# A change to a kernel

A Trainium2 kernel in raw Bass. Each change is traced through the code before it is run; then its result is given, and at the end why.

## The inputs

From the reference program:

~~~python
kernel_name = 'mk_sandwich_d2_jaxref_r8_576b14'
~~~

The reference program's inputs, by name, type and shape:

~~~text
L0_attn_x: float32 [8, 512, 128]
L0_attn_Wq: float32 [4, 128, 128]
L0_attn_bq: float32 [4, 128]
L0_attn_Wk: float32 [4, 128, 128]
L0_attn_bk: float32 [4, 128]
L0_attn_Wv: float32 [4, 128, 128]
L0_attn_bv: float32 [4, 128]
L0_attn_Wo: float32 [4, 128, 128]
L0_attn_bo: float32 [4, 128]
L0_attn_ln1_s: float32 [4, 128]
L0_attn_ln1_b: float32 [4, 128]
L0_attn_W1: float32 [4, 128, 512]
L0_attn_b1: float32 [4, 512]
L0_attn_W2: float32 [4, 512, 128]
L0_attn_b2: float32 [4, 128]
L0_attn_ln2_s: float32 [4, 128]
L0_attn_ln2_b: float32 [4, 128]
L0_ffn_ln_gamma: float32 [128]
L0_ffn_ln_beta: float32 [128]
L0_ffn_fc1_q: int32 [128, 512]
L0_ffn_fc1_scales: float32 [1, 512]
L0_ffn_fc1_bias: float32 [512]
L0_ffn_fc2_q: int32 [512, 128]
L0_ffn_fc2_scales: float32 [4, 128]
L0_ffn_fc2_bias: float32 [128]
L1_attn_W_r: float32 [128, 128]
L1_attn_W_i: float32 [128, 128]
L1_attn_lambd: float32 [128]
L1_ffn_w_gate: float32 [352, 128]
L1_ffn_w_up: float32 [352, 128]
L1_ffn_w_down: float32 [128, 352]
~~~

## The kernel

This version passes the check below. Parts that the changes do not touch are left out, as marked.

~~~python
from contextlib import ExitStack
import concourse.bass as bass
from concourse import mybir
ALU = mybir.AluOpType
ACT = mybir.ActivationFunctionType
AX = mybir.AxisListType
F32 = mybir.dt.float32
F32R = mybir.dt.float32r
I32 = mybir.dt.int32
ds = bass.ds
P = 128
NB = 8
S = 512
C = S // P
BLOCKS = 4
FF = 512
K = FF // P
INNER = 352
JW = [128, 128, 96]
QB = 16
XB = P // QB
HB = INNER // QB
EPS_IN, EPS = 1e-6, 1e-5
QSTEPS = 9
A_BQ, A_BK, A_BV, A_COLS = 384, 385, 386, 387
B_W1, B_W2 = P, P + FF
B_BO, B_S1, B_C1, B_B1, B_B2, B_S2, B_C2, B_COLS = 1152, 1153, 1154, 1155, 1159, 1160, 1161, 1162
LN_BLOCKS = NB
PAIRS = NB // 2
LN_FFN = 0
LN_SCAN = LN_FFN + 4 * PAIRS
LN_OUT = NB + 2 * NB * BLOCKS
def sandwich(nc, x, wa, wb, wri, vecs, q1, q2, s1, s2, b2, wgu, wd, out):
    with ExitStack() as ctx:
        def sb(name, shape, dt=F32):
            return ctx.enter_context(nc.sbuf_tensor(name, shape, dt))
        def sem(name):
            return ctx.enter_context(nc.semaphore(name))
        res = sb("res", [P, NB * S])
        xT = sb("xT", [P, NB * S])
# ... lines 41 to 78 left out
        prs2 = sb("prs2", [P, 2, 2 * C])
# ... lines 80 to 90 left out
        n2 = sb("n2", [P, S])
        cp = [sb(f"cp{p}", [P, S]) for p in range(2)]
        nrm = [n1, r2]
        attn, asum = [a1, cp[0]], [r1, cp[1]]
        nrd = [x1T[0], x1T[1]]
        xn1 = [sb(f"xn1_{p}", [P, S]) for p in range(2)]
# ... lines 97 to 109 left out
        hqT = [fS, a1, r1]
        nmr = sb("nmr", [P, 2, C])
        amax = sb("amax", [P, C * HB])
        scl = [sb(f"scl{p}", [P, C * HB]) for p in range(2)]
        sinv = sb("sinv", [P, C * HB])
        qx = sb("qx", [P, C * INNER])
        qm = [sb("qm", [P, C * INNER]), vT[:, 0:C * INNER]]
        qt = [sb("qt", [P, C * INNER]), vT[:, C * INNER:2 * C * INNER]]
        qmx, qtx = xnb, rr
        bank = [ctx.enter_context(nc.psum_tensor(f"bank{n}", [P, S], F32)) for n in range(8)]
        names = """waits_passed wa_in wb_in wri_in vec_in ffn_in fp4_in out_sent
            ident_ready const_ready zero_ready
            stats_read stats_ready var_ready rstd_ready norm_done r_turned x_turned xT_ready
            wri_turned wri_ready
            bias1_ready bias_ready k_done q_done v_done kneg_done qneg_done kexp_done qexp_done
            qround_done k_ready qkv_used log_done inv_done vT_ready
            wo_done g1_done g2_done h_done hg_done f_done fg_done sum1_done sum2_done x1_ready w1h_ready w1l_ready x1h_ready x1l_ready
            w1f_step pstats_read pstats_ready pvar_ready prstd_ready prs2_step
            x4_copied a_turned a_normed a_added xn1_ready xh_ready h_turned hT_ready silu_done z_done
            xnb_done rr_done d_normed d_added e_normed e_turned
            ri_done tr_done gates_done ix_done lam_step lamx_step decay_done square_done e2_done root_done drive_done scan_done
            s_turned s_normed s_added x_turned2 xq_ready
            wquant_step wq_sub wq_turned wq_ready x_normed quant_step quant_half quant_sub quant_done
            g_done sg_done hb_done t_turned t_ready o_done o_normed o_added nmr_step xh_copied""".split()
        s = {n: sem(n) for n in names}
        x_in = [sem(f"x_in{b}") for b in range(NB)]
        def tok(ap):
            return ap.rearrange("p (c d) -> p c d", c=C)
        def row(t, b):
            return t[:, ds(b * S, S)]
        def wait(eng, name, value):
            eng.wait_ge(s[name], value)
            eng.sem_inc(s["waits_passed"], 1)
        def blocked(t, blocks):
            return t[:, 0:blocks * QB].rearrange("p (n e) -> p n e", e=QB)
        def spread(t, blocks):
            return t[:, 0:blocks].unsqueeze(2).broadcast_to([P, blocks, QB])
        block = ctx.enter_context(nc.Block())
        @block.sync
        def _(sp):
            for b in range(NB):
                sp.dma_start(tok(row(res, b)), x[b].rearrange("(c p) d -> p c d", p=P)).then_inc(x_in[b], 16)
                if b == 1:
                    sp.dma_start(wri_sb[:], wri).then_inc(s["wri_in"], 16)
# ... lines 154 to 166 left out
            sp.dma_start(wd_sb[:], wd).then_inc(s["fp4_in"], 16)
            with sp.Fori(1, BLOCKS) as i:
                sp.wait_ge(s["vT_ready"], i * NB)
                sp.dma_start(wa_sb[:], wa[ds(i, 1)].rearrange("o p n -> (o p) n")).then_inc(s["wa_in"], 16)
                sp.wait_ge(s["xT_ready"], i * NB + NB)
                sp.dma_start(wb_sb[:], wb[ds(i, 1)].rearrange("o p n -> (o p) n")).then_inc(s["wb_in"], 16)
            with sp.Fori(0, NB) as b:
                sp.wait_ge(s["o_added"], b + 1)
                sp.dma_start(out[ds(b, 1)].rearrange("o (c p) d -> p (o c) d", p=P),
                             tok(row(res, b))).then_inc(s["out_sent"], 16)
            sp.wait_ge(s["out_sent"], 16 * NB)
        @block.gpsimd
        def _(pool):
# ... lines 180 to 188 left out
            def inv_std(n, slot, eps):
                wait(pool, "stats_ready", n + 1)
                pool.tensor_scalar(ve[:, slot, :], mv[:, slot, :, 1], eps, None, ALU.add).then_inc(s["var_ready"], 1)
                pool.wait_ge(s["var_ready"], n + 1)
                pool.tensor_tensor(rstd[:, slot, :], ve[:, slot, :], nhalf, ALU.pow).then_inc(s["rstd_ready"], 1)
            def inv_std2(m, g):
                wait(pool, "pstats_ready", m + 1)
                pool.tensor_scalar(pve[:, g, :], pmv[:, g, :, 1], EPS, None, ALU.add).then_inc(s["pvar_ready"], 1)
                pool.wait_ge(s["pvar_ready"], m + 1)
                pool.tensor_tensor(prs[:, g, :], pve[:, g, :], nhalf2[:], ALU.pow).then_inc(s["prstd_ready"], 1)
            def add_to_res(done, signal, src, b):
                wait(pool, done, b + 1)
                pool.tensor_tensor(row(res, b), row(res, b), src[:], ALU.add).then_inc(s[signal], 1)
            with pool.Fori(0, NB // 2) as it:
                for p in range(2):
                    inv_std(2 * it + p, p, EPS)
# ... lines 205 to 212 left out
            def sum1(t, b, par):
                wait(pool, "g2_done", t + 1)
                pool.tensor_tensor(asum[par][:], attn[par][:], row(xT, b), ALU.add).then_inc(s["sum1_done"], 1)
            def sum2(t, par):
                pool.wait_ge(s["fg_done"], t + 1)
                pool.tensor_tensor(r2[:], fS[:], x1T[par][:], ALU.add).then_inc(s["sum2_done"], 1)
            with pool.Fori(0, BLOCKS) as i:
                t0, n0 = i * NB, i * (2 * NB) + LN_BLOCKS
                w1 = wb_sb[:, B_W1:B_W1 + FF]
# ... lines 222 to 227 left out
                inv_std(n0, 1, EPS_IN)
                def step(b, par, ln, prev=True, nxt=True, nxt2=True):
                    if prev:
                        sum2(t0 + b - 1, 1 - par)
                    if nxt:
                        inv_std(ln, 1, EPS_IN)
                    if nxt2:
                        sum1(t0 + b + 2, b + 2, par)
                    if prev:
                        inv_std(ln + int(nxt), 0, EPS_IN)
                step(0, 0, n0 + 1, prev=False)
                with pool.Fori(0, NB // 2 - 2) as j:
                    for u in range(2):
                        step(j * 2 + 1 + u, (1 + u) % 2, n0 + j * 4 + 2 + 2 * u)
                step(NB - 3, 1, n0 + 2 * NB - 6)
                step(NB - 2, 0, n0 + 2 * NB - 4, nxt2=False)
                step(NB - 1, 1, n0 + 2 * NB - 2, nxt=False, nxt2=False)
                sum2(t0 + NB - 1, 1)
                inv_std(n0 + 2 * NB - 1, 0, EPS_IN)
            def norm_of_norm(m, j):
                own = [0]
                def step(ins):
                    own[0] += 1
                    ins.then_inc(s["prs2_step"], 1)
                    wait(pool, "prs2_step", j * 4 + own[0])
                pool.wait_ge(s["prstd_ready"], m + 1)
                step(pool.tensor_tensor(prs2[:, 0, :], prs[:, 0, :], prs[:, 0, :], ALU.mult))
                step(pool.tensor_tensor(prs2[:, 0, :], prs2[:, 0, :], pmv[:, 0, :, 1], ALU.mult))
                step(pool.tensor_scalar(prs2[:, 0, :], prs2[:, 0, :], EPS, None, ALU.add))
                pool.tensor_tensor(prs2[:, 0, :], prs2[:, 0, :], nhalf2[:], ALU.pow).then_inc(s["prs2_step"], 1)
            def ffn_step(j, m, nxt=True, prev=True, body=True):
                if body:
                    for p in range(2):
                        pool.wait_ge(s["xn1_ready"], j * 2 + (p + 1))
                        if prev:
                            pool.wait_ge(s["rr_done"], j * 2 + (p - 1))
                        pool.tensor_tensor(tok(xnb[p][:]), tok(xn1[p][:]),
                                           b2h[:].unsqueeze(1).broadcast_to([P, C, P]), ALU.add)\
                            .then_inc(s["xnb_done"], 1)
                if nxt:
                    inv_std2(m, 0)
                if prev:
                    inv_std2(m + int(nxt), 1)
                if nxt:
                    for p in range(2):
                        add_to_res("a_normed", "a_added", nrm[p], j * 2 + (2 + p))
                if prev:
                    for p in range(2):
                        add_to_res("d_normed", "d_added", nrd[p], j * 2 + (p - 2))
                m = m + int(nxt) + int(prev)
                if nxt:
                    inv_std2(m, 0)
                    norm_of_norm(m, j + 1)
                if prev:
                    inv_std2(m + int(nxt), 1)
            ffn_step(-1, LN_FFN, prev=False, body=False)
            ffn_step(0, LN_FFN + 2, prev=False)
            with pool.Fori(1, PAIRS - 1) as j:
                ffn_step(j, j * 4 + LN_FFN)
            ffn_step(PAIRS - 1, LN_FFN + 4 * PAIRS - 4, nxt=False)
            ffn_step(PAIRS, LN_FFN + 4 * PAIRS - 2, nxt=False, body=False)
            def minus_mean(m, jx):
                pool.wait_ge(s["prstd_ready"], m + 1)
                pool.tensor_tensor(prs2[:, 1, :], prs[:, 1, :], pmv[:, 1, :, 0], ALU.mult)\
                    .then_inc(s["prs2_step"], 1)
                wait(pool, "prs2_step", jx * 2 + (4 * PAIRS + 1))
                pool.tensor_scalar(prs2[:, 1, :], prs2[:, 1, :], -1.0, None, ALU.mult).then_inc(s["prs2_step"], 1)
            def quant_tail(q, m, t, scale, dst, blocks):
                w = blocks * QB
                pool.wait_ge(s["quant_half"], q + 1)
                pool.tensor_tensor(t[:, 0:w], t[:, 0:w], m[:, 0:w], ALU.subtract)\
                    .then_inc(s["quant_sub"], 1)
                pool.wait_ge(s["quant_sub"], q + 1)
                pool.tensor_tensor(dst, blocked(t, blocks), spread(scale, blocks), ALU.mult)\
                    .then_inc(s["quant_done"], 1)
            with pool.Fori(0, NB) as b:
                wait(pool, "decay_done", b + 1)
                pool.tensor_tensor(row(rT, b), row(vT, b), row(vT, b), ALU.mult).then_inc(s["square_done"], 1)
            def scan_step(j, m, prev=True, body=True):
                if body:
                    inv_std2(m, 0)
                if prev:
                    inv_std2(m + int(body), 1)
                    minus_mean(m + int(body), j - 1)
                if body:
                    for p in range(2):
                        add_to_res("s_normed", "s_added", nrm[p], j * 2 + p)
                if prev:
                    for p in range(2):
                        quant_tail(j * 2 + (p - 2), qmx[p], qtx[p], scl[p], blocked(xh[p], C * XB), C * XB)
            scan_step(0, LN_SCAN, prev=False)
            with pool.Fori(1, PAIRS) as j:
                scan_step(j, j * 2 + (LN_SCAN - 1))
            scan_step(PAIRS, LN_SCAN + 2 * PAIRS - 1, body=False)
            def out_norm(b, par):
                n = b + LN_OUT
                inv_std(n, par, EPS)
                pool.wait_ge(s["rstd_ready"], n + 1)
                pool.tensor_tensor(nmr[:, par, :], rstd[:, par, :], mv[:, par, :, 0], ALU.mult)\
                    .then_inc(s["nmr_step"], 1)
                wait(pool, "nmr_step", b * 2 + 1)
                pool.tensor_scalar(nmr[:, par, :], nmr[:, par, :], -1.0, None, ALU.mult).then_inc(s["nmr_step"], 1)
                add_to_res("o_normed", "o_added", nrm[par], b)
            def fp4_step(b, par, prev=True):
                quant_tail(b + NB, qm[par], qt[par], scl[par], hq[par].rearrange("p c (n e) -> p (c n) e", e=QB),
                           C * HB)
                if prev:
                    out_norm(b - 1, 1 - par)
            fp4_step(0, 0, prev=False)
            with pool.Fori(0, NB // 2 - 1) as j:
                for u in range(2):
                    fp4_step(j * 2 + (1 + u), 1 - u)
# ... lines 340 to 342 left out
        def _(act):
            act.wait_ge(s["wri_turned"], 1)
            act.activation(wriT[:].rearrange("p w d -> p (w d)"), bank[0][:, 0:2 * P], ACT.Identity)\
               .then_inc(s["wri_ready"], 1)
            with act.Fori(0, NB // 2) as it:
                for p in range(2):
                    wait(act, "x_turned", it * 2 + p + 1)
                    act.activation(row(xT, it * 2 + p), bank[6 + p][:], ACT.Identity).then_inc(s["xT_ready"], 1)
            act.wait_ge(s["const_ready"], 3)
            act.preload_act_table_set("natural_log_exp_and_others")
            with act.Fori(0, BLOCKS) as i:
# ... lines 354 to 376 left out
                exps(0, 0, True, False)
                with act.Fori(0, NB // 2 - 1) as j:
                    for u in range(2):
                        exps(j * 2 + 1 + u, (1 + u) % 2, True, True)
# ... lines 381 to 384 left out
                def gelu_a(b, par):
                    act.wait_ge(s["wo_done"], t0 + b + 1)
                    act.activation(attn[par][:], bank[0][:], ACT.Gelu_apprx_tanh, bias=wb_sb[:, B_BO:B_BO + 1])\
                       .then_inc(s["g1_done"], 1)
                def gelu_b(b, par):
                    act.wait_ge(s["g1_done"], t0 + b + 1)
                    act.activation(attn[par][:], attn[par][:], ACT.Gelu_apprx_tanh).then_inc(s["g2_done"], 1)
                def gelu_h(b, c):
                    act.wait_ge(s["h_done"], (t0 + b) * 4 + (c + 1))
                    act.activation(hS[c % 2][:], bank[1 + c % 2][:], ACT.Gelu_apprx_tanh,
                                   bias=wb_sb[:, B_B1 + c:B_B1 + c + 1]).then_inc(s["hg_done"], 1)
                def gelu_f(b):
                    act.wait_ge(s["f_done"], t0 + b + 1)
                    act.activation(fS[:], bank[3][:], ACT.Gelu_apprx_tanh, bias=wb_sb[:, B_B2:B_B2 + 1])\
                       .then_inc(s["fg_done"], 1)
                def scale1(n, par):
                    act.wait_ge(s["x_turned"], n + 1)
                    act.activation(x1T[par][:], bank[5][:], ACT.Identity, bias=wb_sb[:, B_C1:B_C1 + 1],
                                   scale=wb_sb[:, B_S1:B_S1 + 1]).then_inc(s["x1_ready"], 1)
                    act.activation(x1h[par][:], bank[5][:], ACT.Identity, bias=wb_sb[:, B_C1:B_C1 + 1],
                                   scale=wb_sb[:, B_S1:B_S1 + 1]).then_inc(s["x1h_ready"], 1)
                def scale2(n, b):
                    wait(act, "x_turned", n + 1)
                    act.activation(row(xT, b), bank[7][:], ACT.Identity, bias=wb_sb[:, B_C2:B_C2 + 1],
                                   scale=wb_sb[:, B_S2:B_S2 + 1]).then_inc(s["xT_ready"], 1)
                def step(b, par, ln, prev=True, prev2=True, nxt=True, nxt2=True):
                    if prev:
                        gelu_f(b - 1)
                    gelu_h(b, 0)
                    gelu_h(b, 1)
                    if nxt2:
                        gelu_a(b + 2, par)
                        gelu_b(b + 2, par)
                    if prev2:
                        scale2(ln - 1, b - 2)
                    gelu_h(b, 2)
                    if nxt:
                        scale1(ln, 1 - par)
                    gelu_h(b, 3)
                for b in range(2):
                    gelu_a(b, b)
                    gelu_b(b, b)
                scale1(n0, 0)
                step(0, 0, n0 + 1, prev=False, prev2=False)
                step(1, 1, n0 + 2, prev2=False)
                with act.Fori(1, NB // 2 - 1) as j:
                    for u in range(2):
                        step(j * 2 + u, u, n0 + j * 4 + 2 * u)
                step(NB - 2, 0, n0 + 2 * NB - 4, nxt2=False)
                step(NB - 1, 1, n0 + 2 * NB - 2, nxt=False, nxt2=False)
                gelu_f(NB - 1)
                act.preload_act_table_set("natural_log_exp_and_others")
                scale2(n0 + 2 * NB - 2, NB - 2)
                scale2(n0 + 2 * NB - 1, NB - 1)
            act.preload_act_table_set("silu_and_others")
            act.wait_ge(s["vec_in"], 16)
            act.wait_ge(s["xT_ready"], NB + NB * BLOCKS)
            def copy_x4(j):
                for p in range(2):
                    act.activation(cp[p][:], row(xT, j * 2 + p), ACT.Identity).then_inc(s["x4_copied"], 1)
            def renorm(j):
                act.wait_ge(s["prs2_step"], j * 4 + 4)
                for p in range(2):
                    act.wait_ge(s["xn1_ready"], j * 2 + (p + 1))
                    for c in range(C):
                        k = p * C + c
                        last = act.activation(xh[p][:, c * P:(c + 1) * P], xn1[p][:, c * P:(c + 1) * P],
                                              ACT.Identity, scale=prs2[:, 0, k:k + 1])
                    last.then_inc(s["xh_ready"], 1)
            def scale_h(j):
                for p in range(2):
                    act.wait_ge(s["h_turned"], j * 2 + (p + 1))
                    act.activation(hT[p][:], bank[6 + p][:], ACT.Identity, bias=vec_sb[:, 1:2],
                                   scale=vec_sb[:, 0:1]).then_inc(s["hT_ready"], 1)
            def copy_xT(j):
                for p in range(2):
                    wait(act, "e_turned", j * 2 + (p + 1))
                    act.activation(row(xT, j * 2 + p), bank[6 + p][:], ACT.Identity).then_inc(s["xT_ready"], 1)
            def ffn_step(j, nxt=True, prev=True):
                if nxt:
                    copy_x4(j + 1)
                for p in range(2):
                    for k in range(K):
                        act.wait_ge(s["h_done"], j * 8 + (4 * NB * BLOCKS + 4 * p + k + 1))
                        act.activation(y[p][:, k, :], bank[k % 2][:], ACT.Silu,
                                       bias=vec_sb[:, 2 + k:3 + k]).then_inc(s["silu_done"], 1)
                if prev:
                    copy_xT(j - 1)
                if nxt:
                    renorm(j + 1)
                    scale_h(j + 1)
            copy_x4(0)
            renorm(0)
            scale_h(0)
            ffn_step(0, prev=False)
            with act.Fori(1, PAIRS - 1) as j:
                ffn_step(j)
            ffn_step(PAIRS - 1, nxt=False)
            copy_xT(PAIRS - 1)
            act.preload_act_table_set("natural_log_exp_and_others")
            act.activation(lam[:, 0:1], vec_sb[:, 6:7], ACT.Abs).then_inc(s["lam_step"], 1)
            act.wait_ge(s["lam_step"], 1)
            act.activation(lam[:, 1:2], lam[:, 0:1], ACT.Exp, scale=-1.0).then_inc(s["lam_step"], 1)
            act.wait_ge(s["lam_step"], 2)
            act.activation(lam[:, 2:3], lam[:, 1:2], ACT.Ln, bias=1.0).then_inc(s["lam_step"], 1)
            act.preload_act_table_set("exp_and_others")
            act.wait_ge(s["lamx_step"], 8)
            def gate(b):
                for g, t in enumerate((rT, iT)):
                    wait(act, "ri_done", b * 2 + (g + 1))
                    act.activation(row(t, b), bank[2 * (b % 2) + g][:], ACT.Tanh, scale=0.5)\
                       .then_inc(s["gates_done"], 1)
            def decay(b):
                act.wait_ge(s["gates_done"], 2 * b + 2)
                act.activation(row(vT, b), row(rT, b), ACT.Exp, bias=lam[:, 6:7], scale=lam[:, 6:7])\
                   .then_inc(s["decay_done"], 1)
            for b in range(NB + 1):
# ... lines 502 to 506 left out
            for b in range(NB):
                act.wait_ge(s["e2_done"], b + 1)
                act.activation(row(rT, b), row(rT, b), ACT.Sqrt, bias=quarter[:], scale=-0.25)\
                   .then_inc(s["root_done"], 1)
            act.preload_act_table_set("silu_and_others")
            act.wait_ge(s["wq_turned"], 1)
            for n in range(2):
                act.activation(wguT[:, n, :], bank[n][:, 0:INNER], ACT.Identity).then_inc(s["wq_ready"], 1)
            act.activation(wdT[:, 0:2, :].rearrange("p j d -> p (j d)"), bank[2][:, 0:2 * P], ACT.Identity)\
               .then_inc(s["wq_ready"], 1)
            act.activation(wdT[0:JW[2], 2, :], bank[2][0:JW[2], 2 * P:3 * P], ACT.Identity).then_inc(s["wq_ready"], 1)
            def scan_step(j):
                wait(act, "prs2_step", j * 2 + 4 * PAIRS)
                for p in range(2):
                    for c in range(C):
                        k = p * C + c
                        last = act.activation(xn1[p][:, c * P:(c + 1) * P],
                                              res[:, ds(j * 2 * S + ((p - 2) * S + c * P), P)],
                                              ACT.Identity, bias=prs2[:, 1, k:k + 1], scale=prs[:, 1, k:k + 1])
                    last.then_inc(s["x_normed"], 1)
                for p in range(2):
                    wait(act, "x_turned2", j * 2 + (p - 1))
                    act.activation(row(xT, j * 2 + (p - 2)), bank[6 + p][:], ACT.Identity).then_inc(s["xq_ready"], 1)
            with act.Fori(1, PAIRS + 1) as j:
                scan_step(j)
            def copy_x(b, par):
                act.activation(hT[par][:], row(xT, b), ACT.Identity).then_inc(s["xh_copied"], 1)
            def gate_silu(b, cs):
                for c in cs:
                    act.wait_ge(s["g_done"], b * C + (c + 1))
                    act.activation(sg[c % 2][:], bank[c % 2][:, 0:INNER], ACT.Silu).then_inc(s["sg_done"], 1)
            def copy_h(b, par):
                for i in range(3):
                    act.wait_ge(s["t_turned"], b * 3 + (i + 1))
                    act.activation(hqT[i][0:JW[i], :], bank[4 + (par + i) % 2][0:JW[i], :], ACT.Identity)\
                       .then_inc(s["t_ready"], 1)
            def out_norm(b, par):
                wait(act, "nmr_step", b * 2 + 2)
                for c in range(C):
                    last = act.activation(nrm[par][:, c * P:(c + 1) * P], bank[6 + par][:, c * P:(c + 1) * P],
                                          ACT.Identity, bias=nmr[:, par, c:c + 1], scale=rstd[:, par, c:c + 1])
                last.then_inc(s["o_normed"], 1)
            def fp4_step(b, par, prev=True, prev2=True, nxt=True, nxt2=True):
                if nxt2:
                    copy_x(b + 2, par)
                if nxt:
                    gate_silu(b + 1, (2, 3))
                if prev:
                    copy_h(b - 1, 1 - par)
                if prev2:
                    out_norm(b - 2, par)
                if nxt2:
                    gate_silu(b + 2, (0, 1))
# ... lines 560 to 574 left out
        def _(pe):
            def turn(dst, src, signal):
                for c in range(C):
                    last = pe.transpose(dst[:, c * P:(c + 1) * P], src[:, c * P:(c + 1) * P], ident[:])
                last.then_inc(signal, 1)
# ... lines 580 to 588 left out
            with pe.Fori(0, BLOCKS) as i:
                t0, n0 = i * NB, i * (2 * NB) + LN_BLOCKS
                wait(pe, "wa_in", i * 16 + 16)
                def kqv(b, par):
                    wait(pe, "qkv_used", t0 + b + 1)
                    pe.wait_ge(s["xT_ready"], t0 + b + 1)
                    xin = row(xT, b)
                    pe.matmul(bank[2 + par][:], wa_sb[:, 0:P], xin, start=True, stop=True).then_inc(s["q_done"], 1)
                    pe.matmul(bank[par][:], wa_sb[:, P:2 * P], xin, start=True, stop=True).then_inc(s["k_done"], 1)
                    pe.matmul(bank[4 + par][:], wa_sb[:, 2 * P:3 * P], xin, start=True, stop=True)\
                      .then_inc(s["v_done"], 1)
# ... lines 600 to 606 left out
                def wo(b):
                    pe.matmul(bank[0][:], wb_sb[:, 0:P], row(vT, b), start=True, stop=True).then_inc(s["wo_done"], 1)
                def in1(t, par):
                    pe.wait_ge(s["sum1_done"], t + 1)
                    turn(bank[4], asum[par], s["r_turned"])
                def out1(n):
                    pe.wait_ge(s["norm_done"], n + 1)
                    turn(bank[5], n1, s["x_turned"])
                def in2(t):
                    pe.wait_ge(s["sum2_done"], t + 1)
                    turn(bank[6], r2, s["r_turned"])
                def out2(n):
                    pe.wait_ge(s["norm_done"], n + 1)
                    turn(bank[7], n2, s["x_turned"])
                def up(b, par, c):
                    if c == 0:
                        pe.wait_ge(s["x1l_ready"], t0 + b + 1)
                    hi, lo = (w[:, c * P:(c + 1) * P] for w in (w1h, w1l))
                    pe.matmul(bank[1 + c % 2][:], hi, x1h[par][:], start=True, stop=False)
                    pe.matmul(bank[1 + c % 2][:], hi, x1l[par][:], start=False, stop=False)
                    pe.matmul(bank[1 + c % 2][:], lo, x1h[par][:], start=False, stop=True).then_inc(s["h_done"], 1)
                def down(b, c, prev):
                    if c == 0 and prev:
                        pe.wait_ge(s["fg_done"], t0 + b)
                    pe.wait_ge(s["hg_done"], (t0 + b) * 4 + (c + 1))
                    mm = pe.matmul(bank[3][:], wb_sb[:, B_W2 + c * P:B_W2 + (c + 1) * P], hS[c % 2][:],
                                   start=(c == 0), stop=(c == K - 1))
                    if c == K - 1:
                        mm.then_inc(s["f_done"], 1)
                def step(b, par, ln, prev=True, prev2=True, nxt=True, nxt2=True):
                    if nxt:
                        in1(t0 + b + 1, 1 - par)
                    up(b, par, 0)
                    up(b, par, 1)
                    if nxt2:
                        wo(b + 2)
                    down(b, 0, prev)
                    if prev2:
                        out2(ln - 1)
                    if prev:
                        in2(t0 + b - 1)
                    up(b, par, 2)
                    if nxt:
                        out1(ln)
                    down(b, 1, prev)
                    up(b, par, 3)
                    down(b, 2, prev)
                    down(b, 3, prev)
                wo(0)
                wait(pe, "g1_done", t0 + 1)
                wo(1)
                in1(t0, 0)
                out1(n0)
                step(0, 0, n0 + 1, prev=False, prev2=False)
                step(1, 1, n0 + 2, prev2=False)
                with pe.Fori(1, NB // 2 - 1) as j:
                    for u in range(2):
                        step(j * 2 + u, u, n0 + j * 4 + 2 * u)
                step(NB - 2, 0, n0 + 2 * NB - 4, nxt2=False)
                step(NB - 1, 1, n0 + 2 * NB - 2, nxt=False, nxt2=False)
                out2(n0 + 2 * NB - 2)
                in2(t0 + NB - 1)
                wait(pe, "xT_ready", t0 + 2 * NB - 1)
                out2(n0 + 2 * NB - 1)
            pe.wait_ge(s["xT_ready"], NB + NB * BLOCKS)
            pe.wait_ge(s["w1f_step"], 5)
            def in_a(j):
                for p in range(2):
                    pe.wait_ge(s["x4_copied"], j * 2 + (p + 1))
                    turn(bank[4 + p], cp[p], s["a_turned"])
            def out_h(j):
                for p in range(2):
                    pe.wait_ge(s["xh_ready"], j * 2 + (p + 1))
                    turn(bank[6 + p], xh[p], s["h_turned"])
            def out_e(j):
                for p in range(2):
                    pe.wait_ge(s["e_normed"], j * 2 + (p + 1))
                    turn(bank[6 + p], xe[p], s["e_turned"])
            def ffn_step(j, nxt=True, prev=True):
                if nxt:
                    in_a(j + 1)
                for p in range(2):
                    pe.wait_ge(s["hT_ready"], j * 2 + (p + 1))
                    for k in range(K):
                        if 4 * p + k >= 2:
                            pe.wait_ge(s["silu_done"], j * 8 + (4 * p + k - 1))
                        pe.matmul(bank[k % 2][:], w1f[:, k * P:(k + 1) * P], hT[p][:], start=True, stop=True)\
                          .then_inc(s["h_done"], 1)
                for p in range(2):
                    pe.wait_ge(s["silu_done"], j * 8 + (4 * p + 4))
                    if prev:
                        pe.wait_ge(s["rr_done"], j * 2 + (p - 1))
                    for c in range(C):
                        for k in range(K):
                            mm = pe.matmul(bank[2 + p][:, c * P:(c + 1) * P], y[p][:, k, c * P:(c + 1) * P],
                                           w2f[:, k, :], start=(k == 0), stop=(k == K - 1))
                    mm.then_inc(s["z_done"], 1)
                if prev:
                    out_e(j - 1)
                if nxt:
                    if prev:
                        wait(pe, "xT_ready", j * 2 + (NB + NB * BLOCKS))
                    out_h(j + 1)
            in_a(0)
            out_h(0)
            ffn_step(0, prev=False)
            with pe.Fori(1, PAIRS - 1) as j:
                ffn_step(j)
            ffn_step(PAIRS - 1, nxt=False)
            pe.wait_ge(s["xT_ready"], NB * BLOCKS + 2 * NB - 2)
            out_e(PAIRS - 1)
            pe.wait_ge(s["wri_ready"], 1)
            for b in range(NB):
                pe.wait_ge(s["xT_ready"], NB + NB * BLOCKS + b + 1)
                for g in range(2):
                    if b >= 2:
                        pe.wait_ge(s["gates_done"], 2 * (b - 2) + g + 1)
                    pe.matmul(bank[2 * (b % 2) + g][:], wriT[:, g, :], row(xT, b), start=True, stop=True)\
                      .then_inc(s["ri_done"], 1)
            pe.wait_ge(s["gates_done"], 2 * NB)
            pe.wait_ge(s["wquant_step"], 2 * QSTEPS)
            for n in range(2):
                for j in range(3):
                    pe.transpose(bank[n][:, j * P:j * P + JW[j]], wguq[0:JW[j], 3 * n + j, :], ident[0:JW[j], 0:JW[j]])
            for j in range(3):
                last = pe.transpose(bank[2][0:JW[j], j * P:(j + 1) * P], wdq[:, j * P:j * P + JW[j]], ident[:])
            last.then_inc(s["wq_turned"], 1)
            def in_s(j, prev=True):
                for p in range(2):
                    pe.wait_ge(s["scan_done"], j * 2 + (p + 1))
                    if prev:
                        pe.wait_ge(s["s_normed"], j * 2 + (p - 1))
                    turn(bank[4 + p], cp[p], s["s_turned"])
            def in_x(j):
                for p in range(2):
                    pe.wait_ge(s["quant_done"], j * 2 + (p + 1))
                    turn(bank[6 + p], xh[p], s["x_turned2"])
            in_s(0, prev=False)
            in_s(1)
            with pe.Fori(1, PAIRS - 1) as j:
                in_s(j + 1)
                in_x(j - 1)
            in_x(PAIRS - 2)
            in_x(PAIRS - 1)
            def gates(b, par, cs, first=False):
                if 0 in cs:
                    pe.wait_ge(s["xh_copied"], b + 1)
                for c in cs:
                    if not first or c >= 2:
                        pe.wait_ge(s["hb_done"], b * C + (c - 1))
                    for g in range(2):
                        mm = pe.matmul(bank[2 * g + c % 2][:, 0:INNER], hT[par][:, c * P:(c + 1) * P],
                                       wguT[:, g, :], start=True, stop=True)
                    mm.then_inc(s["g_done"], 1)
            def out(b, par):
# ... lines 762 to 774 left out
                mm.then_inc(s["o_done"], 1)
            def fp4_step(b, par, prev=True, nxt=True, nxt2=True):
                if nxt:
                    gates(b + 1, 1 - par, (2, 3))
                if prev:
                    out(b - 1, 1 - par)
                if nxt2:
                    gates(b + 2, par, (0, 1))
# ... lines 783 to 795 left out
        def _(dve):
            for n in range(2):
                dve.memset(credit[:, n:n + 1], 0.0).then_inc(s["qkv_used"], 1)
            def stats(n, slot, src):
                for c in range(C):
                    last = dve.bn_stats(st[:, slot, c, :], src[:, c * P:(c + 1) * P])
                last.then_inc(s["stats_read"], 1)
                wait(dve, "stats_read", n + 1)
                for c in range(C):
                    last = dve.bn_aggr(mv[:, slot, c, :], st[:, slot, c, :])
                last.then_inc(s["stats_ready"], 1)
            def norm(n, slot, src, dst):
                dve.wait_ge(s["rstd_ready"], n + 1)
                for c in range(C):
                    last = dve.tensor_scalar(dst[:, c * P:(c + 1) * P], src[:, c * P:(c + 1) * P],
                                             mv[:, slot, c, 0:1], rstd[:, slot, c:c + 1], ALU.subtract, ALU.mult)
                last.then_inc(s["norm_done"], 1)
            def stats2(m, g, srcs, ready):
                for p in range(2):
                    if ready:
                        ready(p)
                    for c in range(C):
                        last = dve.bn_stats(pst[:, g, p * C + c, :], srcs[p][:, c * P:(c + 1) * P])
                last.then_inc(s["pstats_read"], 1)
                wait(dve, "pstats_read", m + 1)
                for k in range(2 * C):
                    last = dve.bn_aggr(pmv[:, g, k, :], pst[:, g, k, :])
                last.then_inc(s["pstats_ready"], 1)
            def norm2(g, srcs, dsts, signal):
                for p in range(2):
                    for c in range(C):
                        k = p * C + c
                        last = dve.tensor_scalar(dsts[p][:, c * P:(c + 1) * P], srcs[p][:, c * P:(c + 1) * P],
                                                 pmv[:, g, k, 0:1], prs[:, g, k:k + 1], ALU.subtract, ALU.mult)
                    last.then_inc(s[signal], 1)
# ... lines 831 to 833 left out
                def own(ins):
                    step[0] += 1
                    ins.then_inc(s[count], 1)
                    dve.wait_ge(s[count], g * per + step[0])
# ... lines 838 to 851 left out
            def quant_weights(g, dst, src, blocks):
                w = blocks * QB
                quant(g, 0, src, blocks, count="wquant_step", per=QSTEPS).then_inc(s["wquant_step"], 1)
                dve.wait_ge(s["wquant_step"], g * QSTEPS + QSTEPS - 1)
                dve.tensor_tensor(qx[:, 0:w], qt[0][:, 0:w], qm[0][:, 0:w], ALU.subtract).then_inc(s["wq_sub"], 1)
                dve.wait_ge(s["wq_sub"], g + 1)
                dve.tensor_tensor(dst, blocked(qx, blocks), spread(scl[0], blocks), ALU.mult)\
                   .then_inc(s["wquant_step"], 1)
            def first_norms(it, later):
                for p in range(2):
                    dve.wait_ge(x_in[it * 2 + p], 16)
                    stats(it * 2 + p, p, row(res, it * 2 + p))
                for p in range(2):
                    if later:
                        dve.wait_ge(s["xT_ready"], it * 2 + (p - 1))
                    norm(it * 2 + p, p, row(res, it * 2 + p), xh[p])
            for it in range(NB // 2):
                first_norms(it, it > 0)
            with dve.Fori(0, BLOCKS) as i:
# ... lines 871 to 875 left out
                def attend(b, par, now, late):
# ... lines 877 to 892 left out
                    if late:
                        dve.wait_ge(s["inv_done"], t0 + b)
                        dve.wait_ge(s["qkv_used"], t0 + b + 2)
                        dve.scalar_tensor_tensor(out=row(vT, b - 1), in0=Q[1 - par], scalar=kv[:, 1 - par:2 - par],
                                                 in1=inv[1 - par], op0=ALU.mult, op1=ALU.mult)\
                           .then_inc(s["vT_ready"], 1)
                attend(0, 0, True, False)
                with dve.Fori(0, NB // 2 - 1) as j:
                    for u in range(2):
                        attend(j * 2 + 1 + u, (1 + u) % 2, True, True)
                attend(NB - 1, 1, True, True)
                attend(NB, 0, False, True)
                def turned(n):
                    dve.wait_ge(s["r_turned"], n + (1 - LN_BLOCKS))
                def rest(r, par):
                    dve.wait_ge(s["x1h_ready"], t0 + r + 1)
                    dve.tensor_tensor(x1l[par][:], x1T[par][:], x1h[par][:].bitcast(F32), ALU.subtract)\
                       .then_inc(s["x1l_ready"], 1)
                def first(n, r):
                    turned(n)
                    stats(n, 1, bank[4])
                    norm(n, 1, bank[4], n1)
                    rest(r, r)
                def both(n, r, par, prev=True):
                    turned(n)
                    stats(n, 1, bank[4])
                    if prev:
                        norm(n - 1, 0, bank[6], n2)
                    norm(n, 1, bank[4], n1)
                    turned(n + 1)
                    stats(n + 1, 0, bank[6])
                    rest(r, par)
                def second(n):
                    turned(n)
                    stats(n, 0, bank[6])
                    norm(n, 0, bank[6], n2)
                first(n0, 0)
                first(n0 + 1, 1)
                both(n0 + 2, 2, 0, prev=False)
                both(n0 + 4, 3, 1)
                with dve.Fori(2, NB // 2) as j:
                    for u in range(2):
                        both(n0 + j * 4 + (2 * u - 2), j * 2 + u, u)
                norm(n0 + 2 * NB - 3, 0, bank[6], n2)
                second(n0 + 2 * NB - 2)
                second(n0 + 2 * NB - 1)
            def rows(j):
                return [row(res, j * 2 + p) for p in range(2)]
            def ffn_step(j, m, nxt=True, prev=True):
                if prev:
                    for p in range(2):
                        dve.wait_ge(s["z_done"], j * 2 + (p - 1))
                        dve.wait_ge(s["xnb_done"], j * 2 + (p - 1))
                        dve.scalar_tensor_tensor(out=rr[p][:], in0=bank[2 + p][:], scalar=0.5, in1=xnb[p][:],
                                                 op0=ALU.mult, op1=ALU.add).then_inc(s["rr_done"], 1)
                if nxt:
                    stats2(m, 0, bank[4:6], lambda p: dve.wait_ge(s["a_turned"], j * 2 + (p + 3)))
                if prev:
                    stats2(m + int(nxt), 1, rr, lambda p: wait(dve, "rr_done", j * 2 + (p - 1)))
                if nxt:
                    dve.wait_ge(s["prstd_ready"], m + 1)
                    norm2(0, bank[4:6], nrm, "a_normed")
                if prev:
                    dve.wait_ge(s["prstd_ready"], m + int(nxt) + 1)
                    norm2(1, rr, nrd, "d_normed")
                m = m + int(nxt) + int(prev)
                if nxt:
                    stats2(m, 0, rows(j + 1), lambda p: wait(dve, "a_added", j * 2 + (p + 3)))
                if prev:
                    stats2(m + int(nxt), 1, rows(j - 1), lambda p: wait(dve, "d_added", j * 2 + (p - 1)))
                if nxt:
                    if prev:
                        wait(dve, "xnb_done", j * 2 + 2)
                    elif j == 0:
                        dve.wait_ge(s["xnb_done"], 2)
                    wait(dve, "prstd_ready", m + 1)
                    norm2(0, rows(j + 1), xn1, "xn1_ready")
                if prev:
                    if not nxt:
                        dve.wait_ge(s["e_turned"], j * 2 - 2)
                    wait(dve, "prstd_ready", m + int(nxt) + 1)
                    norm2(1, rows(j - 1), xe, "e_normed")
            ffn_step(-1, LN_FFN, prev=False)
            ffn_step(0, LN_FFN + 2, prev=False)
            with dve.Fori(1, PAIRS - 1) as j:
                ffn_step(j, j * 4 + LN_FFN)
            ffn_step(PAIRS - 1, LN_FFN + 4 * PAIRS - 4, nxt=False)
            ffn_step(PAIRS, LN_FFN + 4 * PAIRS - 2, nxt=False)
            done = [0]
            def lx(ins):
                done[0] += 1
                ins.then_inc(s["lamx_step"], 1)
                dve.wait_ge(s["lamx_step"], done[0])
            dve.wait_ge(s["lam_step"], 3)
            e, ln_u, t3, t4, t5 = (lam[:, n:n + 1] for n in (1, 2, 3, 4, 5))
            lx(dve.tensor_scalar(t3, e, 1.0, -1.0, ALU.add, ALU.add))
            lx(dve.tensor_scalar(t4, t3, 0.0, None, ALU.is_equal))
            lx(dve.tensor_tensor(t3, t3, t4, ALU.add))
            lx(dve.reciprocal(t5, t3))
            lx(dve.scalar_tensor_tensor(out=t4, in0=ln_u, scalar=t5, in1=t4, op0=ALU.mult, op1=ALU.add))
            lx(dve.tensor_tensor(t4, t4, e, ALU.mult))
            lx(dve.scalar_tensor_tensor(out=t5, in0=vec_sb[:, 6:7], scalar=0.0, in1=t4, op0=ALU.min, op1=ALU.subtract))
            lx(dve.tensor_scalar(lam[:, 6:7], t5, 4.0, None, ALU.mult))
            for b in range(NB):
                dve.wait_ge(s["gates_done"], 2 * b + 2)
                dve.scalar_tensor_tensor(out=row(iT, b), in0=row(iT, b), scalar=1.0, in1=row(xT, b),
                                         op0=ALU.add, op1=ALU.mult).then_inc(s["ix_done"], 1)
                if b:
                    dve.wait_ge(s["square_done"], b)
                    dve.tensor_scalar(row(rT, b - 1), row(rT, b - 1), 1.0, None, ALU.min).then_inc(s["e2_done"], 1)
            dve.wait_ge(s["square_done"], NB)
            dve.tensor_scalar(row(rT, NB - 1), row(rT, NB - 1), 1.0, None, ALU.min).then_inc(s["e2_done"], 1)
            dve.wait_ge(s["fp4_in"], 80)
            quant_weights(0, wguq[:].rearrange("p j (n e) -> p (j n) e", e=QB),
# ... lines 1007 to 1009 left out
            def scan(j):
                for p in range(2):
                    b = j * 2 + p
                    dve.wait_ge(s["root_done"], b + 1)
                    dve.tensor_tensor(row(rT, b), row(rT, b), row(iT, b), ALU.mult).then_inc(s["drive_done"], 1)
                for p in range(2):
                    b = j * 2 + p
                    dve.wait_ge(s["drive_done"], b + 1)
                    dve.tensor_tensor_scan(cp[p][:], row(vT, b), row(rT, b), 0.0, ALU.mult, ALU.add)\
                       .then_inc(s["scan_done"], 1)
            def quant_rows(q, p, src, blocks, free=None, **to):
                quant(q, p, src, blocks, free, **to).then_inc(s["quant_half"], 1)
            def scan_step(j, m, prev=True, body=True, nxt=True):
                if body:
                    stats2(m, 0, bank[4:6], lambda p: dve.wait_ge(s["s_turned"], j * 2 + (p + 1)))
                if prev:
                    stats2(m + int(body), 1, rows(j - 1), lambda p: wait(dve, "s_added", j * 2 + (p - 1)))
                if nxt:
                    scan(j + 1)
                if body:
                    wait(dve, "prstd_ready", m + 1)
                    norm2(0, bank[4:6], nrm, "s_normed")
# ... lines 1032 to 1037 left out
            scan_step(0, LN_SCAN, prev=False)
            with dve.Fori(1, PAIRS - 1) as j:
                scan_step(j, j * 2 + (LN_SCAN - 1))
            scan_step(PAIRS - 1, LN_SCAN + 2 * PAIRS - 3, nxt=False)
            scan_step(PAIRS, LN_SCAN + 2 * PAIRS - 1, body=False, nxt=False)
            def gated(b, par, cs):
                for c in cs:
                    dve.wait_ge(s["sg_done"], b * C + (c + 1))
                    dve.tensor_tensor(hb[par][:, c, :], bank[2 + c % 2][:, 0:INNER], sg[c % 2][:], ALU.mult)\
                       .then_inc(s["hb_done"], 1)
            def out_stats(b, par):
                wait(dve, "o_done", b + 1)
                stats(b + LN_OUT, par, bank[6 + par])
            def fp4_step(b, par, prev=True, nxt=True):
                if nxt:
                    gated(b + 1, 1 - par, (0, 1))
                dve.wait_ge(s["hb_done"], b * C + C)
                quant_rows(b + NB, par, hb[par].rearrange("p c (n e) -> p (c n) e", e=QB), C * HB,
                           free=lambda: dve.wait_ge(s["quant_done"], b + (NB - 1)),
                           between=(lambda: gated(b + 1, 1 - par, (2, 3))) if nxt else None)
                if prev:
                    out_stats(b - 1, 1 - par)
# ... lines 1060 to 1066 left out
def kernel(**inputs):
# ... lines 1068 to 1094 left out
    for name, v in arrays.items():
        v = np.ascontiguousarray(v)
        feeds[f"in_{name}"] = v
        args.append(nc.dram_tensor(f"in_{name}", v.shape, mybir.dt.from_np(v.dtype), kind="ExternalInput").ap())
    args.append(nc.dram_tensor("out_x", (NB, S, P), F32, kind="ExternalOutput").ap())
# ... lines 1100 to 1102 left out
~~~

## The check

Each version is built for the chip and then run in the instruction-level simulator with its race detector on. The run must end, and the outputs must be finite and agree with the reference within bounds. A version can fail by a data race, a semaphore race, a deadlock, NaN or inf, wrong values, a read of memory that it has not written, or a refusal by the build. The simulator fills memory that was never written with NaN and refuses most reads of bytes that still belong to an earlier tile.

## Change 1, to the kernel above

~~~diff
--- before.py
+++ after.py
@@ -125,7 +125,7 @@
             qround_done k_ready qkv_used log_done inv_done vT_ready
             wo_done g1_done g2_done h_done hg_done f_done fg_done sum1_done sum2_done x1_ready w1h_ready w1l_ready x1h_ready x1l_ready
             w1f_step pstats_read pstats_ready pvar_ready prstd_ready prs2_step
-            x4_copied a_turned a_normed a_added xn1_ready xh_ready h_turned hT_ready silu_done z_done
+             a_turned a_normed a_added xn1_ready xh_ready h_turned hT_ready silu_done z_done
             xnb_done rr_done d_normed d_added e_normed e_turned
             ri_done tr_done gates_done ix_done lam_step lamx_step decay_done square_done e2_done root_done drive_done scan_done
             s_turned s_normed s_added x_turned2 xq_ready
@@ -439,9 +439,6 @@
             act.preload_act_table_set("silu_and_others")
             act.wait_ge(s["vec_in"], 16)
             act.wait_ge(s["xT_ready"], NB + NB * BLOCKS)
-            def copy_x4(j):
-                for p in range(2):
-                    act.activation(cp[p][:], row(xT, j * 2 + p), ACT.Identity).then_inc(s["x4_copied"], 1)
             def renorm(j):
                 act.wait_ge(s["prs2_step"], j * 4 + 4)
                 for p in range(2):
@@ -461,8 +458,6 @@
                     wait(act, "e_turned", j * 2 + (p + 1))
                     act.activation(row(xT, j * 2 + p), bank[6 + p][:], ACT.Identity).then_inc(s["xT_ready"], 1)
             def ffn_step(j, nxt=True, prev=True):
-                if nxt:
-                    copy_x4(j + 1)
                 for p in range(2):
                     for k in range(K):
                         act.wait_ge(s["h_done"], j * 8 + (4 * NB * BLOCKS + 4 * p + k + 1))
@@ -473,7 +468,6 @@
                 if nxt:
                     renorm(j + 1)
                     scale_h(j + 1)
-            copy_x4(0)
             renorm(0)
             scale_h(0)
             ffn_step(0, prev=False)
@@ -672,8 +666,10 @@
             pe.wait_ge(s["w1f_step"], 5)
             def in_a(j):
                 for p in range(2):
-                    pe.wait_ge(s["x4_copied"], j * 2 + (p + 1))
-                    turn(bank[4 + p], cp[p], s["a_turned"])
+                    b = 2 * j + p
+                    if j:
+                        pe.wait_ge(s["a_normed"], b - 1)
+                    turn(bank[4 + p], xT[:, b * S:(b + 1) * S], s["a_turned"])
             def out_h(j):
                 for p in range(2):
                     pe.wait_ge(s["xh_ready"], j * 2 + (p + 1))
@@ -682,9 +678,7 @@
                 for p in range(2):
                     pe.wait_ge(s["e_normed"], j * 2 + (p + 1))
                     turn(bank[6 + p], xe[p], s["e_turned"])
-            def ffn_step(j, nxt=True, prev=True):
-                if nxt:
-                    in_a(j + 1)
+            def ffn_step(j, nxt, prev, nxt2):
                 for p in range(2):
                     pe.wait_ge(s["hT_ready"], j * 2 + (p + 1))
                     for k in range(K):
@@ -701,18 +695,19 @@
                             mm = pe.matmul(bank[2 + p][:, c * P:(c + 1) * P], y[p][:, k, c * P:(c + 1) * P],
                                            w2f[:, k, :], start=(k == 0), stop=(k == K - 1))
                     mm.then_inc(s["z_done"], 1)
+                    if p == 0 and nxt2:
+                        in_a(j + 2)
                 if prev:
                     out_e(j - 1)
                 if nxt:
                     if prev:
-                        wait(pe, "xT_ready", j * 2 + (NB + NB * BLOCKS))
+                        pe.wait_ge(s["xT_ready"], j * 2 + (NB + NB * BLOCKS))
                     out_h(j + 1)
             in_a(0)
+            in_a(1)
             out_h(0)
-            ffn_step(0, prev=False)
-            with pe.Fori(1, PAIRS - 1) as j:
-                ffn_step(j)
-            ffn_step(PAIRS - 1, nxt=False)
+            for j in range(PAIRS):
+                ffn_step(j, nxt=j < PAIRS - 1, prev=j > 0, nxt2=j < PAIRS - 2)
             pe.wait_ge(s["xT_ready"], NB * BLOCKS + 2 * NB - 2)
             out_e(PAIRS - 1)
             pe.wait_ge(s["wri_ready"], 1)
@@ -938,7 +933,7 @@
                 second(n0 + 2 * NB - 1)
             def rows(j):
                 return [row(res, j * 2 + p) for p in range(2)]
-            def ffn_step(j, m, nxt=True, prev=True):
+            def ffn_step(j, m, nxt=True, prev=True, first=False):
                 if prev:
                     for p in range(2):
                         dve.wait_ge(s["z_done"], j * 2 + (p - 1))
@@ -946,6 +941,8 @@
                         dve.scalar_tensor_tensor(out=rr[p][:], in0=bank[2 + p][:], scalar=0.5, in1=xnb[p][:],
                                                  op0=ALU.mult, op1=ALU.add).then_inc(s["rr_done"], 1)
                 if nxt:
+                    if not first:
+                        wait(dve, "prs2_step", j * 4 + 2)
                     stats2(m, 0, bank[4:6], lambda p: dve.wait_ge(s["a_turned"], j * 2 + (p + 3)))
                 if prev:
                     stats2(m + int(nxt), 1, rr, lambda p: wait(dve, "rr_done", j * 2 + (p - 1)))
@@ -968,11 +965,10 @@
                     wait(dve, "prstd_ready", m + 1)
                     norm2(0, rows(j + 1), xn1, "xn1_ready")
                 if prev:
-                    if not nxt:
-                        dve.wait_ge(s["e_turned"], j * 2 - 2)
+                    wait(dve, "xT_ready", j * 2 + (NB * BLOCKS + NB - 2))
                     wait(dve, "prstd_ready", m + int(nxt) + 1)
                     norm2(1, rows(j - 1), xe, "e_normed")
-            ffn_step(-1, LN_FFN, prev=False)
+            ffn_step(-1, LN_FFN, prev=False, first=True)
             ffn_step(0, LN_FFN + 2, prev=False)
             with dve.Fori(1, PAIRS - 1) as j:
                 ffn_step(j, j * 4 + LN_FFN)
~~~

### Trace

1. The hunks in order.
 - Names: `x4_copied` goes; every other semaphore stays.
 - ACT: `copy_x4` and its calls go, so ACT no longer writes `cp[0]`, `cp[1]` from xT in this phase.
 - PE `in_a(j)`: source becomes `xT[:, b * S:(b + 1) * S]`, destination bank 4+p, wait is `a_normed >= b - 1` when j > 0.
 - PE `ffn_step`: `in_a(j + 1)` at its head goes; `in_a(j + 2)` stands after the p = 0 z_done matmuls; `in_a(1)` is issued before `out_h(0)`; the loop is unrolled; `wait(pe, "xT_ready", ...)` becomes a plain wait_ge.
 - DVE `ffn_step`: new `first`; new wait `prs2_step >= j*4+2` before `stats2(m, 0, bank[4:6], ...)`; the `e_turned` wait before `xe` becomes `xT_ready >= 2j+38`.

2. Names. `x4_copied` was waited on only in the old `in_a` and incremented only in `copy_x4`; both are gone from the printed lines. PE `ffn_step` is called with nxt, prev and nxt2 each time. `first` is given for j = -1 and defaults elsewhere. No missing name is seen.

3. The new transpose source. Who writes xT rows 0..7 before `in_a(0)`? PE has passed `pe.wait_ge(s["xT_ready"], NB + NB * BLOCKS)`, which is 40, and the last `scale2` writes make 40. The operand is SBUF, F32, [128, 128] per chunk, like cp. The later writer of row 2k+p is `copy_xT(k)`, behind `e_turned >= 2k+p+1`; PE issues `out_e(k)` after `in_a(k)`, and by the Trainium skill's TensorE page matmuls complete in program order. Closed.

4. Bank 4+p overwritten too early? `in_a(1)`, p=0: b=2, waits a_normed >= 1; p=1: b=3, waits 2. `norm2(0, bank[4:6], nrm, "a_normed")` increments once per p after four reads, so 1 means bank 4 of pair 0 is consumed and 2 means bank 5. Middle trip, `in_a(2)`: waits 3 and 4, pair 1's norms. Last, `in_a(3)`: waits 5 and 6, pair 2's. Before `in_a(0)`, bank 5's ACT readers (`scale1`) precede the last xT_ready on ACT's FIFO, and bank 4's DVE readers precede the last norm_done awaited in `out2`. Banks are sound.

5. Deadlock? `in_a(1)` stands before `out_h(0)` and needs DVE `ffn_step(-1)` norm2, which needs a_turned 2 and Pool's prstd_ready 1; neither needs `out_h(0)`. `in_a(2)` in PE step 0 needs a_normed 4, from DVE `ffn_step(0)`, which needs a_turned 4 (done by `in_a(1)`) and prs2_step 2 (Pool, step -1). `in_a(3)` in PE step 1 needs a_normed 6 from DVE step 1, which needs z_done 2, prs2_step 6, a_turned 6; all are earlier. DVE `xT_ready`: j=1 asks 40; j=2 asks 42, `copy_xT(0)` after `out_e(0)` in PE step 1, fed by e_normed 2 of DVE step 1; j=3 asks 44 likewise; j=4 asks 46, `copy_xT(2)`, fed by `out_e(2)` in PE step 3 and e_normed 6 of DVE step 3. PE's waits of 42 and 44 at j=1, 2 follow `out_e(0)`, `out_e(1)`. No cycle.

6. What did the old place of `in_a(j + 1)` order? It stood after `out_h(j)`, which waits `xh_ready >= 2j+p+1`. So a_turned for pair j+1 implied ACT's `renorm(j)` was finished, and DVE's wait on a_turned carried that. Now a_turned for pair j+1 comes before `out_h(j)`. `renorm(j)` reads `xn1[p]` and `prs2[:, 0, k:k + 1]`, and writes xh. Each later writer needs a new path.

7. pmv slot 0. `norm_of_norm` step 2 reads `pmv[:, 0, :, 1]`. DVE step 0 waits prs2_step >= 2, step 1 >= 6, step 2 >= 10, each the count after that pair's second step (4 per pair). That covers Pool's read of pmv, but only Pool's; ACT's reads come after 4j+4.

8. Is xn1 of pair 0 protected from pair 1's write? The reader, ACT `renorm(0)`: waits prs2_step >= 4 and xn1_ready >= 1, 2, then eight activations reading xn1[0], xn1[1]. Its completion is signalled by xh_ready 1 and 2.
 The writer, DVE `ffn_step(0, LN_FFN + 2, prev=False)`, m=2, ends with `norm2(0, rows(j + 1), xn1, "xn1_ready")`. Its waits, in order:
 - prs2_step >= 2: Pool.
 - a_turned >= 3, 4: PE `in_a(1)`, before `out_h(0)`. PE's waits up to there are xT_ready 40, w1f_step 5, a_normed 1 and 2. None follows `renorm(0)`.
 - pstats_read, own. prstd_ready >= 3: Pool, after `xnb` and its pstats_ready wait.
 - a_added >= 3, 4: Pool, behind a_normed.
 - `dve.wait_ge(s["xnb_done"], 2)`: Pool's reads of xn1, which wait on xn1_ready.
 - prstd_ready >= 4: Pool, behind pstats_ready.
 Pool in that stretch waits on xn1_ready, pstats_ready, pvar_ready, a_normed and its own steps; with prev=False there is no rr_done. Nothing waits on xh_ready, h_turned, hT_ready, silu_done or z_done. So no chain runs from ACT's reads of xn1 to DVE's overwrite.

9. Could some other wait save it? `wait(dve, "xT_ready", ...)` stands under `if prev:` and after norm2 into xn1; at j=0 it is absent, at j=1 it asks 40, already met. At j=1, DVE writes xn1 for pair 2 after z_done 2, which follows hT_ready 2, so `renorm(0)` is covered, but `renorm(1)`, on ACT after pair 0's silus, is not: a_turned 5, 6 come from `in_a(2)` in PE step 0, ahead of `out_h(1)`. The gap repeats there.

10. Same question for prs2 slot 0. Pool `ffn_step(0)` runs `norm_of_norm(m, 1)`, whose first step writes `prs2[:, 0, :]`. By step 8's list it waits on nothing after `renorm(0)`, which reads those columns as scale. A second unordered pair; prs2_step 4 orders only Pool's writes before ACT's reads.

11. Remaining places. xe: `e_normed` writes now wait xT_ready 2j+38; at j=2 that is 42, past both transposes of xe pair 0. For j=4 the old e_turned 6 is implied by 46. nrm[0], nrm[1] are rewritten after a_added of the pair before, since DVE waits on it in its previous step. cp has no use here until the scan. All hold. The left-out lines 97 to 109 may alias buffers, but cannot add a wait to the chains above.

12. Weighing. Banks, counts and progress hold. The fault is the lost xh_ready edge: DVE's pair-1 write of xn1 and Pool's pair-1 write of prs2 are unordered against `renorm(0)` on ACT. The missing order is there on every schedule, though whether stale or new values are read depends on timing. With the race detector on, a data race is the expected first report, most likely on prs2 slot 0 or xn1, with wrong values only a later possibility.

Verdict before the run: it fails with a data race (chance of passing: 5 in 100).

### Result

The version failed with a data race.

~~~text
RaceCondition: Single-core race (core 0)
WRITE(prs2) without proper synchronization with prior op READ(prs2) which is Activation instruction #522, but this WRITE is only synchronized with Activation instructions through #521.
Prior Instruction I-1189 : ACT Activation wait:S[xn1_ready]>=1 out=[dt.float32@xh0_set:[[512, 128], [1, 128]]] in=[dt.float32@xn1_0_set:[[512, 128], [1, 128]], 0, dt.float32@prs2_set:[[16, 128], [1, 1]], 0] func=ActivationFunctionType.Identity 
Current Instruction I-402 :  PL TensorTensor wait:S[prstd_ready]>=4 out=[dt.float32@prs2_set:[[16, 128], [1, 8]]] in=[dt.float32@prs_set:[[16, 128], [1, 8]], dt.float32@prs_set:[[16, 128], [1, 8]]] op=AluOpType.mult  update:S[prs2_step]++1
~~~

## Trying a fix

Step 10 found this pair and steps 8 and 9 its twin on xn1. I-1189, ACT #522, is a `renorm(0)` read; I-402, with `prstd_ready` >= 4, is the first write of `norm_of_norm(m, 1)`. One Pool wait on `xh_ready` ahead of `inv_std2(m, 0)` must cover both.

~~~diff
--- before.py
+++ after.py
@@ -277,4 +277,6 @@
                 m = m + int(nxt) + int(prev)
                 if nxt:
+                    if body:
+                        pool.wait_ge(s["xh_ready"], j * 2 + 2)
                     inv_std2(m, 0)
                     norm_of_norm(m, j + 1)
~~~

Pool's wait for 2j+2 puts `renorm(j)` before both the prs2 write and the `prstd_ready` count that DVE awaits before overwriting xn1. `renorm(j)` needs only pair j's xn1 and prs2, earlier silus and `copy_xT(j - 2)`, all fed by earlier steps, so no cycle is seen. With `body` false nothing was read yet. The remaining risk is a buffer alias in left-out lines whose order also rested on the old place of `in_a`. Chance of passing: 84 in 100.

The patched version passed the check.

The run confirms that one Pool wait closes the reported race and that no further fault shows in the simulator; the patched version was not run on a chip. It cures the fault. It gives up Pool's chance to run `inv_std2(m, 0)` beside `renorm(j)`. No other place needs mending. The forecast's "needs only" is too narrow: on ACT, `scale_h(j - 1)` with its `h_turned` waits also stands before `renorm(j)`.

## Why change 1 failed

The writer needs a wait chain from the reader. Before the change, `out_h(j)` ahead of `in_a(j + 1)`, and `x4_copied` raised behind `renorm(j)`, gave it through `a_turned`. The Trainium skill's overview says engines run in parallel and unsynchronised access to the same memory is a real hazard. The order is missing on a chip too; whether values go wrong depends on timing, not run.

The trace in hindsight. Step 6 found the lost edge, and step 10 named the reported pair. Step 6 names only the `out_h(j)` carrier; `x4_copied` was a second one.

The message does not report the `xn1` overwrite of steps 8 and 9, but the code shows it. In the patched version the one wait covers it too, for every later pair, since DVE awaits `prstd_ready` before `norm2` into `xn1`. No run tested that pair alone.

The result settles that the `prs2` order is absent. The patched version's pass fits steps 4 and 5 on banks and progress. The fault itself rested on no left-out line.

To carry over. When a PE transpose is moved ahead of another whose wait it used to inherit, or an ACT copy that fed it is removed, list every buffer whose rewrite relied on that inherited order, including small scale operands such as `prs2`, and find a new wait chain from each reader to the next writer.
